# A change to a kernel

A Trainium2 kernel in raw Bass. Each change is traced through the code before it is run; then its result is given, and at the end why.

## The inputs

The reference program's inputs, by name, type and shape:

~~~text
L0_attn_x: float32 [1, 2048, 128]
L0_attn_kernel: float32 [3, 16, 128, 64]
L0_attn_WO: float32 [1, 1024, 128]
L0_ffn_W1: float32 [512, 128]
L0_ffn_b1: float32 [512]
L0_ffn_W2: float32 [128, 512]
L0_ffn_b2: float32 [128]
L1_attn_qkv_w: float32 [3072, 128]
L1_attn_out_w: float32 [128, 1024]
L1_attn_bias_p: float32 [16, 1, 1]
L1_attn_bias_a: float32 [16, 1, 1]
L1_attn_rope_freqs: float32 [32]
L1_ffn_Wr: float32 [128, 8]
L1_ffn_br: float32 [8]
L1_ffn_ln_g: float32 [128]
L1_ffn_ln_b: float32 [128]
L1_ffn_W1: float32 [8, 128, 512]
L1_ffn_b1: float32 [8, 512]
L1_ffn_W2: float32 [8, 512, 128]
L1_ffn_b2: float32 [8, 128]
~~~

## The kernel

This version passes the check below. Parts that the changes do not touch are left out, as marked.

~~~python
import concourse.bass as bass
from concourse import mybir
from contextlib import ExitStack
F32 = mybir.dt.float32
F16 = mybir.dt.float16
BF16 = mybir.dt.bfloat16
ALU = mybir.AluOpType
ACT = mybir.ActivationFunctionType
AX = mybir.AxisListType
P = 128
D = 128
S = 2048
H = 16
DH = 64
NT = S // P
QC = 512
NC = S // QC
NCH = H * NC
NS = NT // 2
FF = 512
FT = FF // P
NE = 8
LN_EPS = 1e-05
PEAK_MIN = 1e-15
MAXROW = P
RING = 6
LAG = 2
ROUND = 12582912.0
LINE = 2 * S
# ... lines 30 to 36 stand in the diff
    def sb(self, name, shape, dt=F32):
        return self.ctx.enter_context(self.nc.sbuf_tensor(name, shape, dt))
    def ps(self, name, shape, dt=F32):
        return self.ctx.enter_context(self.nc.psum_tensor(name, shape, dt))
    def sem(self, name):
        return self.ctx.enter_context(self.nc.semaphore(name))
def flat(ap):
    return ap.rearrange("p a b -> p (a b)")
def constants_stage(nc, k, x):
    with ExitStack() as ctx:
        m = Memory(nc, ctx)
        zeroed, made, loaded = m.sem("c_zeroed"), m.sem("c_made"), m.sem("c_loaded")
        block = ctx.enter_context(nc.Block())
        @block.sync
        def _(sp):
            sp.dma_start(k.x[:, :, :], x.rearrange("a (t p) m -> p (a t) m", p=P)).then_inc(loaded, 16)
            sp.wait_ge(loaded, 16)
        @block.gpsimd
        def _(pool):
            nc.gpsimd.memset(k.ident[:, :], 0.0).then_inc(zeroed, 1)
            nc.gpsimd.memset(k.ones[:, :], 1.0)
            pool.wait_ge(zeroed, 1)
            nc.gpsimd.affine_select(out=k.ident[:, :], in_=k.ident[:, :], compare_op=ALU.not_equal, fill=1.0,
                                    base=0, pattern=[[-1, P]], channel_multiplier=1).then_inc(made, 1)
            pool.wait_ge(made, 1)
            nc.gpsimd.tensor_copy(k.ident16[:, :], k.ident[:, :])
def layernorm_stage(nc, k, tag, src, dst, dstT, affine=None):
    with ExitStack() as ctx:
        m = Memory(nc, ctx)
        stats, mv = m.sb(tag + "stats", [P, NT, 6]), m.sb(tag + "mv", [P, NT, 2])
        std, rstd = m.sb(tag + "std", [P, NT]), m.sb(tag + "rstd", [P, NT])
        tp = m.ps(tag + "tp", [P, 4, 4, P])
        stats_done, mv_done, var_done = m.sem(tag + "stats_done"), m.sem(tag + "mv_done"), m.sem(tag + "var_done")
        std_done, rstd_done, tile_done = m.sem(tag + "std_done"), m.sem(tag + "rstd_done"), m.sem(tag + "tile_done")
        turned, copied, scaled = m.sem(tag + "turned"), m.sem(tag + "copied"), m.sem(tag + "scaled")
        block = ctx.enter_context(nc.Block())
        @block.vector
        def _(ve):
            for t in range(NT):
                nc.vector.bn_stats(stats[:, t, :], src[:, t, :]).then_inc(stats_done, 1)
            for t in range(NT):
                ve.wait_ge(stats_done, t + 1)
                nc.vector.bn_aggr(mv[:, t, :], stats[:, t, :]).then_inc(mv_done, 1)
            ve.wait_ge(mv_done, NT)
            nc.vector.tensor_scalar(std[:, :], mv[:, :, 1], LN_EPS, None, ALU.add).then_inc(var_done, 1)
            ve.wait_ge(std_done, 1)
            nc.vector.reciprocal(rstd[:, :], std[:, :]).then_inc(rstd_done, 1)
            ve.wait_ge(rstd_done, 1)
            if affine is not None:
                ve.wait_ge(affine[2], 32)
            for t in range(NT):
                ins = nc.vector.tensor_scalar(dst[:, t, :], src[:, t, :], mv[:, t, 0:1], rstd[:, t:t + 1],
                                              ALU.subtract, ALU.mult)
                if affine is None:
                    ins.then_inc(tile_done, 1)
                else:
                    gain, shift, _ = affine
                    ins.then_inc(scaled, 1)
                    ve.wait_ge(scaled, 2 * t + 1)
                    nc.vector.tensor_tensor(dst[:, t, :], dst[:, t, :], gain, ALU.mult).then_inc(scaled, 1)
                    ve.wait_ge(scaled, 2 * t + 2)
                    nc.vector.tensor_tensor(dst[:, t, :], dst[:, t, :], shift, ALU.add).then_inc(tile_done, 1)
        @block.tensor
        def _(pe):
            for t in range(NT):
                pe.wait_ge(tile_done, t + 1)
                nc.tensor.transpose(tp[:, t // 4, t % 4, :], dst[:, t, :], k.ident[:, :]).then_inc(turned, 1)
        @block.scalar
        def _(act):
            act.wait_ge(var_done, 1)
            nc.scalar.activation(std[:, :], std[:, :], ACT.Sqrt).then_inc(std_done, 1)
            for g in range(4):
                act.wait_ge(turned, 4 * g + 4)
                nc.scalar.activation(dstT[:, 4 * g * P:4 * (g + 1) * P], flat(tp[:, g, :, :]), ACT.Copy)\
                   .then_inc(copied, 1)
def ternary_ffn_stage(nc, k, W1, b1, W2, b2, gate):
    with ExitStack() as ctx:
        m = Memory(nc, ctx)
        w = m.sb("tf_w", [P, 2, FF])
        mag = m.sb("tf_mag", [P, 2, FF])
        part, scale = m.sb("tf_part", [P, 2]), m.sb("tf_scale", [P, 2])
# ... lines 118 to 123 left out
        loaded, mags, summed, scaled = m.sem("tf_loaded"), m.sem("tf_mags"), m.sem("tf_summed"), m.sem("tf_scaled")
        chain, turned, copied = m.sem("tf_chain"), m.sem("tf_turned"), m.sem("tf_copied")
        up, act_done, down, gated = m.sem("tf_up"), m.sem("tf_act"), m.sem("tf_down"), m.sem("tf_gated")
# ... lines 127 to 136 left out
        def _(act):
# ... lines 138 to 140 left out
            for i in range(2):
                act.wait_ge(turned, i + 1)
                nc.scalar.activation(wT[:, i, :], ps[:, 1 + i, :], ACT.Copy).then_inc(copied, 1)
            for j in range(FT):
                for c in range(NC):
                    n = NC * j + c
                    act.wait_ge(up, n + 1)
                    nc.scalar.activation(hT[:, j, c * QC:(c + 1) * QC], ps[:, n % 4, :], ACT.Gelu,
                                         bias=bias1[:, j:j + 1]).then_inc(act_done, 1)
            for g in range(NT // 4):
                act.wait_ge(down, g + 1)
                nc.scalar.activation(flat(gate[:, 4 * g:4 * g + 4, :]), ps[:, 4 + g, :], ACT.Silu).then_inc(gated, 1)
        @block.vector
        def _(ve):
# ... lines 155 to 161 left out
            for i in range(2):
                link(nc.vector.reduce_sum(part[:, i:i + 1], mag[:, i, :], AX.X))
            ve.wait_ge(summed, 1)
            link(nc.vector.tensor_scalar(scale[:, :], ps[:, 0, 0:2], 1.0 / (FF * D), 1e-08, ALU.mult, ALU.max))
            link(nc.vector.tensor_scalar(above[:, :], scale[:, :], 0.5, None, ALU.mult))
            link(nc.vector.tensor_scalar(below[:, :], scale[:, :], -0.5, None, ALU.mult))
            for i in range(2):
# ... lines 169 to 172 left out
                nc.vector.tensor_tensor(t[:, i, :], t[:, i, :], w[:, i, :], ALU.add).then_inc(scaled, 1)
        @block.tensor
        def _(pe):
            pe.wait_ge(chain, 2)
            nc.tensor.matmul(ps[:, 0, 0:2], k.ones[:, 0:P], part[:, :], start=True, stop=True).then_inc(summed, 1)
            for i in range(2):
                pe.wait_ge(scaled, i + 1)
                for j in range(FT):
                    last = nc.tensor.transpose(ps[:, 1 + i, j * P:(j + 1) * P], t[:, i, j * P:(j + 1) * P],
                                               k.ident[:, :])
                last.then_inc(turned, 1)
            pe.wait_ge(copied, 2)
            for j in range(FT):
                for c in range(NC):
                    n = NC * j + c
                    if n >= 4:
                        pe.wait_ge(act_done, n - 3)
                    nc.tensor.matmul(ps[:, n % 4, :], wT[:, 0, j * P:(j + 1) * P], k.xnT[:, c * QC:(c + 1) * QC],
                                     start=True, stop=True).then_inc(up, 1)
            pe.wait_ge(act_done, FT * NC)
            for q in range(NT):
# ... lines 194 to 197 left out
                last = nc.tensor.matmul(o, k.ones[0:1, 0:P], bias2[:, :], start=False, stop=True)
                if q % 4 == 3:
                    last.then_inc(down, 1)
# ... lines 201 to 205 left out
def start_weight_loads(nc, k, w, W, Wo, loaded):
    with nc.Block() as block:
        @block.sync
        def _(sp):
# ... lines 210 to 212 left out
            for half in range(2):
                sp.dma_start(k.wo[half * DH:(half + 1) * DH, :, :],
                             Wo[0].rearrange("(d h) m -> d h m", h=H)).then_inc(loaded, 16)
def turn_weights_stage(nc, k, w, Wqkv, Wo):
    with ExitStack() as ctx:
# ... lines 218 to 222 left out
        loaded, loaded_o, turned, copied = m.sem("tw_loaded"), m.sem("tw_loaded_o"), m.sem("tw_turned"), m.sem("tw_copied")
# ... lines 224 to 231 left out
        def _(pe):
            pe.wait_ge(loaded, 16)
            for g in range(NG):
# ... lines 235 to 238 left out
                for q in range(4):
                    t = 4 * g + q
                    src = raw[:, t, :] if t < NW else out2[:, t - NW, :, :].rearrange("p a d -> p (a d)")
                    last = nc.tensor.transpose(ps[:, g % 8, q, :], src, k.ident[:, :])
                last.then_inc(turned, 1)
        @block.scalar
        def _(act):
            for g in range(NG):
# ... lines 247 to 251 left out
                else:
                    dst = flat(k.wo[:, n - NW:n - NW + 4, :])
                nc.scalar.activation(dst, flat(ps[:, g % 8, :, :]), ACT.Copy).then_inc(copied, 1)
# ... lines 255 to 257 left out
def rope_stage(nc, k, table, freqs):
    with ExitStack() as ctx:
# ... lines 260 to 263 left out
        loaded, counted, chain, reduced, done_ = (m.sem("rp_loaded"), m.sem("rp_counted"), m.sem("rp_chain"),
                                                  m.sem("rp_reduced"), m.sem("rp_done"))
# ... lines 266 to 275 left out
        def _(ve):
# ... lines 277 to 286 left out
            for i in range(2):
                quarter = 0.25 if i == 0 else 0.0
                r = table[:, i, :]
                link(nc.vector.tensor_scalar(turns[:, :], ang[:, :], 0.15915494309189535, quarter, ALU.mult, ALU.add))
                link(nc.vector.tensor_scalar(turns[:, :], turns[:, :], ROUND, ROUND, ALU.add, ALU.subtract))
                for j, part in enumerate(TWO_PI_PARTS):
                    link(nc.vector.scalar_tensor_tensor(r, turns[:, :], -part, ang[:, :] if j == 0 else r,
                                                        ALU.mult, ALU.add))
                if i == 0:
                    link(nc.vector.tensor_scalar(r, r, HALF_PI, None, ALU.add))
# ... lines 297 to 302 left out
def bias_stage(nc, k, bias_p, bias_a):
    with ExitStack() as ctx:
# ... lines 305 to 308 left out
        loaded, counted, chain, ready = m.sem("bs_loaded"), m.sem("bs_counted"), m.sem("bs_chain"), m.sem("bs_ready")
        logged, biased, stored = m.sem("bs_logged"), m.sem("bs_biased"), m.sem("bs_stored")
# ... lines 311 to 324 left out
        def _(ve):
# ... lines 326 to 331 left out
            link(nc.vector.reciprocal(unit[:, :], k.sscale[0:H, :]))
# ... lines 333 to 341 left out
        def _(act):
# ... lines 343 to 345 left out
            nc.scalar.activation(dist[:, :], dist[:, :], ACT.Ln, scale=a[:, 0:1], bias=k.ones[0:H, 0:1])\
               .then_inc(logged, 1)
def qkv_stage(nc, k, layer, w, softmax_scale, rope=None, weights=None):
    rotate = rope is not None
    with ExitStack() as ctx:
        m = Memory(nc, ctx)
        g = f"q{layer}_"
# ... lines 353 to 357 left out
        NB = 4
# ... lines 359 to 362 left out
        chain, turned, peaked = m.sem(g + "chain"), m.sem(g + "turned"), m.sem(g + "peaked")
        job, high, low, stored = m.sem(g + "job"), m.sem(g + "high"), m.sem(g + "low"), [m.sem(g + "stored0"), m.sem(g + "stored1")]
        wready, scaled = m.sem(g + "wready"), m.sem(g + "scaled")
        prod, rot = m.sem(g + "prod"), m.sem(g + "rot")
# ... lines 367 to 380 left out
        def _(ve):
# ... lines 382 to 397 left out
            link(nc.vector.reciprocal(inv[:, :], bc[:, :]))
# ... lines 399 to 408 left out
            nc.vector.tensor_scalar(flat(k.wo[:, :, :]), flat(k.wo[:, :, :]), bc[:, 2:3], None, ALU.mult)
# ... lines 410 to 431 left out
                    if j == len(pairs) - 1:
                        rotated_low(j)
                    continue
                n = NV + j
                b = (j // 2) % 2
                if j // 2 >= 2:
                    ve.wait_ge(stored[b], 32 * (j // 4))
                ve.wait_ge(high, n + 1)
                sl = slice(half * 1024, (half + 1) * 1024)
                nc.vector.tensor_tensor(ol[:, b, sl], ps[:, n % NB, :], oh[:, b, sl], ALU.subtract).then_inc(low, 1)
        @block.scalar
        def _(act):
            for n in range(NV):
                act.wait_ge(job, n + 1)
                nc.scalar.activation(k.va[:, n, 0:512], ps[:, n % NB, 0:512], ACT.Copy).then_inc(high, 1)
            for j, (pr, i, half) in enumerate(pairs):
                n = NV + j
                b = (j // 2) % 2
                if j // 2 >= 2:
                    act.wait_ge(stored[b], 32 * (j // 4))
                if rotate:
                    act.wait_ge(rot, j + 1)
                    src = t1[:, j % 2, :]
                else:
                    act.wait_ge(job, n + 1)
                    src = ps[:, n % NB, :]
                nc.scalar.activation(oh[:, b, half * 1024:(half + 1) * 1024], src, ACT.Copy).then_inc(high, 1)
        if rotate:
            @block.gpsimd
            def _(pool):
                for j in range(len(pairs)):
                    pool.wait_ge(prod, 2 * j + 2)
                    nc.gpsimd.tensor_tensor(t1[:, j % 2, :], t1[:, j % 2, :], t2[:, j % 2, :], ALU.add)\
                      .then_inc(rot, 1)
        @block.tensor
        def _(pe):
            pe.wait_ge(scaled, 1)
            nc.tensor.transpose(ps[0:3, 0, 0:P], bc[:, :], k.ident[:, :]).then_inc(turned, 1)
            pe.wait_ge(scaled, 2)
            nc.tensor.matmul(ps[:, 1, 0:3], k.ones[0:3, 0:P], diag[:, :], start=True, stop=True).then_inc(peaked, 1)
            pe.wait_ge(wready, 1)
            for n in range(NV):
                if n >= NB:
                    pe.wait_ge(low, n - NB + 1)
                    pe.wait_ge(high, n - NB + 1)
                for c in range(2):
                    last = nc.tensor.matmul(ps[:, n % NB, c * 512:(c + 1) * 512], k.xnT[:, n * P:(n + 1) * P],
                                            w[:, 2, c * 512:(c + 1) * 512], start=True, stop=True)
                last.then_inc(job, 1)
            pe.wait_ge(wready, 5 if rotate else 3)
            for j, (pr, i, half) in enumerate(pairs):
                if rotate:
                    if j == 0:
                        pe.wait_ge(low, NV)
                        pe.wait_ge(high, NV)
                    if j >= 2:
                        pe.wait_ge(prod, 2 * (j - 1))
                    for c in range(2):
                        q0 = half * 1024 + c * 512
                        for u, mat in enumerate((w, wsw)):
                            last = nc.tensor.matmul(ps[:, 2 * (j % 2) + u, c * 512:(c + 1) * 512],
                                                    mat[:, i, pr * P:(pr + 1) * P], k.xnT[:, q0:q0 + 512],
                                                    start=True, stop=True)
                    last.then_inc(job, 1)
                    continue
                n = NV + j
                pe.wait_ge(low, n - NB + 1)
                pe.wait_ge(high, n - NB + 1)
                for c in range(2):
                    q0 = half * 1024 + c * 512
                    last = nc.tensor.matmul(ps[:, n % NB, c * 512:(c + 1) * 512], w[:, i, pr * P:(pr + 1) * P],
                                            k.xnT[:, q0:q0 + 512], start=True, stop=True)
                last.then_inc(job, 1)
def attention_stage(nc, k, layer, bias=False):
    with ExitStack() as ctx:
        m = Memory(nc, ctx)
        g = f"a{layer}_"
        qh, ql = m.sb(g + "qh", [P, 2 * S], F16), m.sb(g + "ql", [P, 2 * S], F16)
        kh, kl = m.sb(g + "kh", [P, 2 * S], F16), m.sb(g + "kl", [P, 2 * S], F16)
        lower = m.sb(g + "lower", [P, P], F16)
# ... lines 512 to 518 stand in the diff
        st = m.ps(g + "st", [P, 2, 2 * QC])
        jb = m.ps(g + "jb", [P, 2 * QC])
        ov = m.ps(g + "ov", [P, QC])
        xb = m.ps(g + "xb", [P, QC])
# ... lines 523 to 528 stand in the diff
        row_ready, row_done = m.sem(g + "row_ready"), m.sem(g + "row_done")
# ... lines 530 to 536 stand in the diff
        block = ctx.enter_context(nc.Block())
        def summed_by(step):
            n, s = divmod(step, NS)
            return pool_adds * n + min(max(1, s), pool_adds)
        @block.sync
        def _(sp):
            for h in range(H):
                if h >= 1:
                    sp.wait_ge(loaded, 16 * loads * h)
                if h >= 2:
                    sp.wait_ge(st_read, NS * NC * (h - 1))
                at = slice((h % 2) * S, (h % 2 + 1) * S)
                pr, half = h // 2, slice((h % 2) * DH, (h % 2 + 1) * DH)
                for low in (slice(0, DH), slice(DH, P)):
                    sp.dma_start(qh[low, at], k.qk_high[0, pr][half, :]).then_inc(loaded, 16)
                    sp.dma_start(kh[low, at], k.qk_high[1, pr][half, :]).then_inc(loaded, 16)
                    sp.dma_start(ql[low, at], k.qk_low[0, pr][half, :]).then_inc(loaded, 16)
                    sp.dma_start(kl[low, at], k.qk_low[1, pr][half, :]).then_inc(loaded, 16)
                if bias:
                    sp.dma_start(tab[:, h % 2, :], k.bias_rows(h)).then_inc(loaded, 16)
        @block.tensor
        def _(pe):
            def maxima(n, j):
                if j == 0 and n % NC == 0:
                    pe.wait_ge(loaded, 16 * loads * (n // NC + 1))
                if NJ * n + j >= 1:
                    pe.wait_ge(max_done, NJ * n + j)
                base = (n // NC % 2) * S
                q0 = base + (n % NC) * QC + (j // 2) * P
                k0 = base + (j % 2) * 2 * QC
                nc.tensor.matmul(jb[:, 0:QC], qh[0:DH, q0:q0 + P], kh[0:DH, k0:k0 + QC], start=True, stop=True)
                nc.tensor.matmul(jb[:, QC:2 * QC], qh[DH:P, q0:q0 + P], kh[DH:P, k0 + QC:k0 + 2 * QC],
# ... lines 569 to 576 stand in the diff
                last.then_inc(row_ready, 1)
            def scores(n, s):
                step = NS * n + s
                base = (n // NC % 2) * S
                q0 = base + (n % NC) * QC
                if s == 0:
                    pe.wait_ge(row_done, n + 1)
                if step >= 2:
                    pe.wait_ge(st_read, step - 1)
                for r, (keys, queries) in enumerate(((kh, qh), (kh, ql), (kl, qh), (lower, rows))):
                    for t in range(2):
                        half = slice(t * DH, (t + 1) * DH)
                        k0 = base + (2 * s + t) * P
                        w = lower[half, :] if r == 3 else keys[half, k0:k0 + P]
                        x = rows[half, n % 2, :] if r == 3 else queries[half, q0:q0 + QC]
                        last = nc.tensor.matmul(st[:, step % 2, t * QC:(t + 1) * QC], w, x,
                                                start=(r == 0), stop=(r == 3))
                last.then_inc(st_ready, 1)
            def values(n, s):
                step = NS * n + s
                pe.wait_ge(exp_done, step + 1)
                if s == 0 and n >= 1:
                    pe.wait_ge(ov_saved, n)
                h = n // NC
                for t in range(2):
                    last = nc.tensor.matmul(ov[t * DH:(t + 1) * DH, :], k.va[:, 2 * s + t, h * DH:(h + 1) * DH],
# ... lines 603 to 626 stand in the diff
                maxima(0, j)
            row(0)
            for j in range(NJ):
                maxima(1, j)
            def ahead(n, s):
# ... lines 632 to 641 stand in the diff
                for s in range(NS):
                    step = NS * n + s
                    if bias:
                        if step + 1 < NCH * NS:
                            scores(*divmod(step + 1, NS))
                        ahead(n, s)
                        between(n, s)
                    elif s % 2 == 0:
                        ahead(n, s)
                        scores(n, s)
                        scores(n, s + 1)
                        ahead(n, s + 1)
                        between(n, s + 1)
                    if s % 2 == 0 and step >= LAG:
                        values(*divmod(step - LAG, NS))
# ... lines 657 to 664 stand in the diff
                act.wait_ge(merged, n + 1)
                if n >= 1:
                    act.wait_ge(row_ready, n)
                nc.scalar.activation(m4w[:, :, 0:DH + 1:DH], m4[:, :].unsqueeze(2).broadcast_to([P, 4, 2]), ACT.Copy,
                                     scale=1.0 / MAXROW).then_inc(m4_done, 1)
            def row(n):
                act.wait_ge(row_ready, n + 1)
                nc.scalar.activation(rows[:, n % 2, :], xb[:, :], ACT.Copy).then_inc(row_done, 1)
            def exponent(n, s):
                step = NS * n + s
                r = step % RING
                if bias:
                    act.wait_ge(added, step + 1)
                    nc.scalar.activation(prob[:, r, :], prob[:, r, :], ACT.Exp, scale=k.sscale[:, 0:1])\
                       .then_inc(exp_done, 1)
                else:
                    act.wait_ge(st_ready, step + 1)
                    if step >= RING:
                        act.wait_ge(pv_done, step - RING + 1)
                        act.wait_ge(summed, summed_by(step - RING))
                    nc.scalar.activation(prob[:, r, :], st[:, step % 2, :], ACT.Exp, scale=k.sscale[:, 0:1])\
                       .then_inc(exp_done, 1)
# ... lines 687 to 694 stand in the diff
            for n in range(NCH):
                for s in range(NS):
# ... lines 697 to 707 stand in the diff
                ve.wait_ge(max_ready, NJ * n + j + 1)
                if bias:
                    c0 = 2 * QC + (n % NC) * QC + (j // 2) * P - (j % 2) * 2 * QC
                    nc.vector.tensor_tensor_reduce(
                        out=junk[:, :], in0=jb[:, :], in1=tab[:, n // NC % 2, c0:c0 + 2 * QC][:, ::-1], scale=1.0,
                        scalar=-3.0e38, op0=ALU.add, op1=ALU.max, accum_out=mx[:, j // 2, j % 2:j % 2 + 1])\
                      .then_inc(max_done, 1)
                else:
                    nc.vector.reduce_max(mx[:, j // 2, j % 2:j % 2 + 1], jb[:, :], AX.X).then_inc(max_done, 1)
            def merge(n):
                ve.wait_ge(max_done, NJ * n + NJ)
                if n >= 1:
                    ve.wait_ge(m4_done, n)
                nc.vector.tensor_reduce(m4[:, :], mx[:, :, :], AX.X, ALU.max).then_inc(merged, 1)
                ve.wait_ge(merged, n + 1)
            def add_bias(n, s):
                step = NS * n + s
                ve.wait_ge(st_ready, step + 1)
                if step >= RING:
                    ve.wait_ge(pv_done, step - RING + 1)
                    ve.wait_ge(summed, summed_by(step - RING))
                c0 = S - QC + 2 * s * P - (n % NC) * QC
                first = tab[:, n // NC % 2, c0:c0 + QC]
                window = bass.AP(first.tensor, first.offset, [first.ap[0], [P, 2], [1, QC]])
# ... lines 732 to 745 stand in the diff
            for j in range(NJ):
                maxima(0, j)
            merge(0)
            for j in range(NJ):
                maxima(1, j)
            for n in range(NCH):
                if n + 1 < NCH:
                    merge(n + 1)
                for s in range(NS):
                    if bias:
# ... lines 756 to 767 stand in the diff
            for piece in pieces:
                nc.gpsimd.memset(piece, 0.0).then_inc(zeroed, 1)
# ... lines 770 to 779 stand in the diff
                    first = prob[:, (step - 1) % RING, :] if s == 1 else t
                    if s >= 2:
                        pool.wait_ge(summed, pool_adds * n + s - 1)
# ... lines 783 to 788 stand in the diff
        prod, summed, stored = m.sem(f"m{layer}_prod"), m.sem(f"m{layer}_sum"), m.sem(f"m{layer}_stored")
        block = ctx.enter_context(nc.Block())
        @block.vector
        def _(ve):
            for t in range(NT):
                nc.vector.tensor_tensor(k.acc[:, t, :], k.acc[:, t, :], gate[:, t, :], ALU.mult).then_inc(prod, 1)
            for t in range(NT):
                ve.wait_ge(prod, t + 1)
                nc.vector.tensor_tensor(k.x[:, t, :], k.x[:, t, :], k.acc[:, t, :], ALU.add).then_inc(summed, 1)
        if out is not None:
            @block.sync
            def _(sp):
                o = out.rearrange("a (t p) m -> p (a t) m", p=P)
                for q in range(4):
                    sp.wait_ge(summed, 4 * q + 4)
                    sp.dma_start(o[:, 4 * q:4 * q + 4, :], k.x[:, 4 * q:4 * q + 4, :]).then_inc(stored, 16)
                sp.wait_ge(stored, 64)
def experts_stage(nc, k, t):
    with ExitStack() as outer:
        mo = Memory(nc, outer)
        nT = mo.sb("ex_nT", [D, S])
        onehot = mo.sb("ex_onehot", [P, NT, NE])
        oneT, oneT16 = mo.sb("ex_oneT", [NE, S]), mo.sb("ex_oneT16", [NE, S], F16)
        prob = mo.sb("ex_prob", [P, NT])
        w1, w2 = mo.sb("ex_w1", [D, NE, FF]), mo.sb("ex_w2", [P, FT, NE, D])
        gain, shift = mo.sb("ex_gain", [P, D]), mo.sb("ex_shift", [P, D])
        affine_loaded, weights_loaded = mo.sem("ex_affine_loaded"), mo.sem("ex_weights_loaded")
        def start_loads(sp):
            sp.dma_start(gain[:, :], t["L1_ffn_ln_g"].partition_broadcast(P)).then_inc(affine_loaded, 16)
            sp.dma_start(shift[:, :], t["L1_ffn_ln_b"].partition_broadcast(P)).then_inc(affine_loaded, 16)
            sp.dma_start(w1[:, :, :], t["L1_ffn_W1"].rearrange("e m f -> m e f")).then_inc(weights_loaded, 16)
            for j in range(FT):
                sp.dma_start(w2[:, j, :, :], t["L1_ffn_W2"][:, j * P:(j + 1) * P, :].rearrange("e f d -> f e d"))\
                  .then_inc(weights_loaded, 16)
        router_stage(nc, k, t, onehot, oneT, oneT16, prob, start_loads)
        layernorm_stage(nc, k, "n2_", k.xn, k.acc, nT, affine=(gain[:, :], shift[:, :], affine_loaded))
        expert_products_stage(nc, k, t, nT, onehot, oneT, oneT16, prob, w1, w2, weights_loaded)
def router_stage(nc, k, t, onehot, oneT, oneT16, prob, start_loads):
    with ExitStack() as ctx:
        m = Memory(nc, ctx)
        wr, br = m.sb("rt_w", [D, NE]), m.sb("rt_b", [1, NE])
        logit, rank = m.sb("rt_logit", [P, NT, NE]), m.sb("rt_rank", [P, NT, NE])
        ranki = m.sb("rt_ranki", [P, NT, NE], mybir.dt.int32)
        e, top = m.sb("rt_e", [P, NT, NE]), m.sb("rt_top", [P, NT])
        ps = m.ps("rt_ps", [P, NT, NE])
        tp = m.ps("rt_tp", [NE, 4, 512])
        loaded, made, counted, chain = m.sem("rt_loaded"), m.sem("rt_made"), m.sem("rt_counted"), m.sem("rt_chain")
        shifted, exped, chosen, turned, copied = (m.sem("rt_shifted"), m.sem("rt_exped"), m.sem("rt_chosen"),
                                                  m.sem("rt_turned"), m.sem("rt_copied"))
        block = ctx.enter_context(nc.Block())
        @block.sync
        def _(sp):
            sp.dma_start(wr[:, :], t["L1_ffn_Wr"]).then_inc(loaded, 16)
            sp.dma_start(br[:, :], t["L1_ffn_br"].rearrange("(a e) -> a e", a=1)).then_inc(loaded, 16)
            start_loads(sp)
        @block.gpsimd
        def _(pool):
            nc.gpsimd.iota(ranki[:, :, :], pattern=[[0, NT], [-1, NE]], base=NE, channel_multiplier=0)\
              .then_inc(counted, 1)
        @block.tensor
        def _(pe):
            pe.wait_ge(loaded, 32)
            for q in range(NT):
                nc.tensor.matmul(ps[:, q, :], k.xnT[:, q * P:(q + 1) * P], wr[:, :], start=(q == 0), stop=False,
                                 skip_group_check=True)
                last = nc.tensor.matmul(ps[:, q, :], k.ones[0:1, 0:P], br[:, :], start=False, stop=True,
                                        skip_group_check=True)
            last.then_inc(made, 1)
            pe.wait_ge(chosen, 1)
            for q in range(NT):
                last = nc.tensor.transpose(tp[:, q // 4, (q % 4) * P:(q % 4 + 1) * P], onehot[:, q, :], k.ident[:, :])
            last.then_inc(turned, 1)
        @block.vector
        def _(ve):
            done = 0
            def link(ins):
                nonlocal done
                done += 1
                ins.then_inc(chain, 1)
                ve.wait_ge(chain, done)
# ... lines 869 to 881 left out
            link(nc.vector.tensor_reduce(prob[:, :], e[:, :, :], AX.X, ALU.add))
            link(nc.vector.reciprocal(prob[:, :], prob[:, :]))
        @block.scalar
        def _(act):
# ... lines 886 to 888 left out
            for c in range(4):
                nc.scalar.activation(oneT[:, c * 512:(c + 1) * 512], tp[:, c, :], ACT.Copy).then_inc(copied, 1)
                nc.scalar.activation(oneT16[:, c * 512:(c + 1) * 512], tp[:, c, :], ACT.Copy).then_inc(copied, 1)
def expert_products_stage(nc, k, t, nT, onehot, oneT, oneT16, prob, w1, w2, weights_loaded):
    with ExitStack() as ctx:
# ... lines 894 to 896 left out
        room = flat(k.va[:, :, :])
        masked = room[:, 0:2 * NE * QC].rearrange("p (b e q) -> p b e q", b=2, e=NE)
        hT = room[:, 2 * NE * QC:2 * (NE + FT) * QC].rearrange("p (b j q) -> p b j q", b=2, j=FT)
        mk = m.ps("ep_mk", [P, 2, QC])
        up = m.ps("ep_up", [P, 2, QC])
        dn = m.ps("ep_dn", [P, 2, 512])
        bb = m.ps("ep_bb", [P, 512])
        loaded, picked, spread, maskd = m.sem("ep_loaded"), m.sem("ep_picked"), m.sem("ep_spread"), m.sem("ep_masked")
        up_done, relu_done, dn_done, sum_done = m.sem("ep_up"), m.sem("ep_relu"), m.sem("ep_dn"), m.sem("ep_sum")
        biased, chain, gated = m.sem("ep_biased"), m.sem("ep_chain"), m.sem("ep_gated")
        y = k.acc
# ... lines 908 to 913 left out
        def _(pe):
            pe.wait_ge(picked, 1)
            def masks(c):
                for e in range(NE):
# ... lines 918 to 920 left out
                    nc.tensor.matmul(mk[:, n % 2, :], pick[:, e, :], oneT16[:, c * QC:(c + 1) * QC],
# ... lines 922 to 925 left out
            for c in range(NC):
                pe.wait_ge(maskd, NE * (c + 1))
                for j in range(FT):
# ... lines 929 to 931 left out
                    nc.tensor.matmul(up[:, n % 2, :], b1[:, j * P:(j + 1) * P], oneT[:, c * QC:(c + 1) * QC],
                                     start=True, stop=False)
                    for e in range(NE):
                        last = nc.tensor.matmul(up[:, n % 2, :], w1[:, e, j * P:(j + 1) * P], masked[:, c % 2, e, :],
                                                start=False, stop=(e == NE - 1))
                    last.then_inc(up_done, 1)
                if c + 1 < NC:
                    masks(c + 1)
                pe.wait_ge(relu_done, FT * (c + 1))
                for q in range(4):
# ... lines 942 to 945 left out
                    for half in range(2):
                        for j in range(FT):
                            last = nc.tensor.matmul(
# ... lines 949 to 951 left out
                    last.then_inc(dn_done, 1)
        @block.vector
        def _(ve):
            nc.vector.tensor_copy(pick[:, :, :], k.ident[0:NE, 0:NE].unsqueeze(2).broadcast_to([NE, NE, P]))\
              .then_inc(picked, 1)
            def mask(c):
                for e in range(NE):
                    n = NE * c + e
                    ve.wait_ge(spread, n + 1)
                    nc.vector.tensor_tensor(masked[:, c % 2, e, :], mk[:, n % 2, :], nT[:, c * QC:(c + 1) * QC],
# ... lines 962 to 964 left out
            for c in range(NC):
                if c + 1 < NC:
# ... lines 967 to 969 left out
                for q in range(4):
# ... lines 971 to 974 left out
                    for e in range(NE):
                        ve.wait_ge(chain, done)
                        ins = nc.vector.scalar_tensor_tensor(
                            y[:, n, :], dn[:, e // 4, (e % 4) * D:(e % 4 + 1) * D], onehot[:, n, e:e + 1],
                            y[:, n, :], ALU.mult, ALU.add)
# ... lines 980 to 985 left out
        def _(act):
            for c in range(NC):
# ... lines 988 to 993 left out
            for n in range(NT):
                act.wait_ge(sum_done, n + 1)
                nc.scalar.activation(k.gate[:, n, :], y[:, n, :], ACT.Silu, scale=prob[:, n:n + 1]).then_inc(gated, 1)
class Shared:
    pass
def build(nc, t, out):
    with ExitStack() as ctx:
# ... lines 1001 to 1003 left out
        k.room = m.sb("room", [P, RING * 2 * QC])
        k.xn = k.room[:, 0:NT * D].rearrange("p (t d) -> p t d", d=D)
        k.xnT = k.room[:, NT * D:NT * D + S]
        k.acc = m.sb("acc", [P, NT, D])
        k.gate = m.sb("gate", [P, NT, D])
        k.va = m.sb("va", [P, NT, H * DH])
        k.wo = m.sb("wo", [P, H, D])
        k.sscale = m.sb("sscale", [P, 1])
        k.ident, k.ident16 = m.sb("ident", [P, P]), m.sb("ident16", [P, P], F16)
        k.ones = m.sb("ones", [P, P])
# ... lines 1014 to 1035 left out
        attention_stage(nc, k, 1, bias=True)
# ... lines 1037 to 1055 left out
~~~

## The check

Each version is built for the chip and then run in the instruction-level simulator with its race detector on. The run must end, and the outputs must be finite and agree with the reference within bounds. A version can fail by a data race, a semaphore race, a deadlock, NaN or inf, wrong values, a read of memory that it has not written, or a refusal by the build. The simulator fills memory that was never written with NaN and refuses most reads of bytes that still belong to an earlier tile.

## Change 1, to the kernel above

~~~diff
--- before.py
+++ after.py
@@ -30,7 +30,7 @@
 BW = S - P + S - QC + QC
 AHEAD = 2
 NJ = 8
-ROW_STEP, OUT_STEPS = 5, (3, 7)
+SUM_STEP, ROW_STEP, OUT_STEP = (3, 4), (5, 2), (7, 6)
 class Memory:
     def __init__(self, nc, ctx):
         self.nc, self.ctx = nc, ctx
@@ -512,7 +512,7 @@
         rows = m.sb(g + "rows", [P, 2, QC], F16)
         m4w = m.sb(g + "m4w", [P, 4, P], F16)
         mx, m4 = m.sb(g + "mx", [P, 4, 2]), m.sb(g + "m4", [P, 4])
-        rs = m.sb(g + "rs", [P, 2, 2])
+        rs = m.sb(g + "rs", [P, 4])
         total = m.sb(g + "total", [P, 2, 2 * QC])
         osb = m.sb(g + "osb", [P, QC])
         prob = k.room[:, :].rearrange("p (r w) -> p r w", r=RING)
@@ -523,6 +523,7 @@
         if bias:
             tab = m.sb(g + "tab", [P, 2, BW])
             junk = m.sb(g + "junk", [P, 2 * QC], BF16)
+            part = m.sb(g + "part", [P, QC])
         ones_set, loaded = m.sem(g + "ones_set"), m.sem(g + "loaded")
         max_ready, max_done = m.sem(g + "max_ready"), m.sem(g + "max_done")
         merged, m4_done = m.sem(g + "merged"), m.sem(g + "m4_done")
@@ -530,7 +531,9 @@
         st_ready, exp_done, added = m.sem(g + "st_ready"), m.sem(g + "exp_done"), m.sem(g + "added")
         zeroed, summed, folded = m.sem(g + "zeroed"), m.sem(g + "summed"), m.sem(g + "folded")
         pv_done, ov_saved = m.sem(g + "pv_done"), m.sem(g + "ov_saved")
-        proj_ready, proj_done, rs_done = m.sem(g + "proj_ready"), m.sem(g + "proj_done"), m.sem(g + "rs_done")
+        sum_ready, rs_done = m.sem(g + "sum_ready"), m.sem(g + "rs_done")
+        proj_ready, proj_done, accumulated = m.sem(g + "proj_ready"), m.sem(g + "proj_done"), m.sem(g + "accumulated")
+        sum_step, row_step, out_step = SUM_STEP[layer], ROW_STEP[layer], OUT_STEP[layer]
         st_read = added if bias else exp_done
         loads = 8 + (1 if bias else 0)
         pool_adds = NS - 1
@@ -569,8 +572,10 @@
                                  start=True, stop=True).then_inc(max_ready, 1)
             def row(n):
                 pe.wait_ge(m4_done, n + 1)
-                if n >= 2:
-                    pe.wait_ge(proj_done, 2 * (n - 2) + 1)
+                if bias and n >= 3:
+                    pe.wait_ge(proj_done, n - 2)
+                if not bias and n >= 2:
+                    pe.wait_ge(rs_done, n - 1)
                 for t in range(4):
                     last = nc.tensor.matmul(xb[:, t * P:(t + 1) * P], m4w[:, t, :], k.ident16[:, :],
                                             start=True, stop=True)
@@ -603,24 +608,22 @@
                                             prob[:, step % RING, t * QC:(t + 1) * QC],
                                             start=(s == 0), stop=(s == NS - 1))
                 last.then_inc(pv_done, 1)
-            def project(n, e):
-                if e == 0:
-                    pe.wait_ge(ov_saved, n + 1)
-                    pe.wait_ge(folded, n + 1)
-                    pe.wait_ge(row_done, n + 1)
-                    if n >= 1:
-                        pe.wait_ge(proj_done, 2 * n)
-                else:
-                    pe.wait_ge(row_done, min(n + 3, NCH))
-                    pe.wait_ge(proj_done, 2 * n + 1)
-                for t in range(2):
-                    q = (2 * e + t) * P
-                    nc.tensor.matmul(xb[:, 2 * P + t:2 * P + t + 1], total[:, n % 2, q:q + P], k.ones[:, 0:1],
-                                     start=(t == 0), stop=True, skip_group_check=True)
-                for t in range(2):
-                    q = (2 * e + t) * P
-                    last = nc.tensor.matmul(xb[:, t * P:(t + 1) * P], osb[:, q:q + P], k.wo[:, n // NC, :],
-                                            start=False, stop=True, skip_group_check=True)
+            def sums(n):
+                pe.wait_ge(folded, n + 1)
+                pe.wait_ge(row_done, min(n + (3 if bias else 2), NCH))
+                if n >= 1:
+                    pe.wait_ge(proj_done, n)
+                for q in range(4):
+                    last = nc.tensor.matmul(xb[:, q:q + 1], total[:, n % 2, q * P:(q + 1) * P], k.ones[:, 0:1],
+                                            start=(q == 0), stop=True, skip_group_check=True)
+                last.then_inc(sum_ready, 1)
+            def project(n):
+                pe.wait_ge(ov_saved, n + 1)
+                pe.wait_ge(rs_done, n + 1)
+                pe.wait_ge(row_done, min(n + 3, NCH))
+                for q in range(4):
+                    last = nc.tensor.matmul(xb[:, q * P:(q + 1) * P], osb[:, q * P:(q + 1) * P], k.wo[:, n // NC, :],
+                                            start=True, stop=True)
                 last.then_inc(proj_ready, 1)
             pe.wait_ge(ones_set, 2)
             for j in range(NJ):
@@ -632,10 +635,12 @@
                 if n + AHEAD < NCH:
                     maxima(n + AHEAD, s)
             def between(n, s):
-                if s == ROW_STEP and n + 1 < NCH:
+                if s == row_step and n + 1 < NCH:
                     row(n + 1)
-                if s in OUT_STEPS and n >= 1:
-                    project(n - 1, OUT_STEPS.index(s))
+                if s == sum_step and n >= 1:
+                    sums(n - 1)
+                if s == out_step and n >= 1:
+                    project(n - 1)
             if bias:
                 scores(0, 0)
             for n in range(NCH):
@@ -657,8 +662,8 @@
                         values(*divmod(step - LAG + 1, NS))
             for s in range(NS - LAG, NS):
                 values(NCH - 1, s)
-            for e in range(2):
-                project(NCH - 1, e)
+            sums(NCH - 1)
+            project(NCH - 1)
         @block.scalar
         def _(act):
             def divide_maxima(n):
@@ -687,8 +692,16 @@
             def copy_out(n):
                 act.wait_ge(pv_done, NS * (n + 1))
                 if n >= 1:
-                    act.wait_ge(proj_ready, 2 * n)
+                    act.wait_ge(proj_ready, n)
                 nc.scalar.activation(osb[:, :], ov[:, :], ACT.Copy).then_inc(ov_saved, 1)
+            def scale(n):
+                act.wait_ge(proj_ready, n + 1)
+                if n >= 1:
+                    act.wait_ge(accumulated, n)
+                for q in range(4):
+                    last = nc.scalar.activation(part[:, q * P:(q + 1) * P], xb[:, q * P:(q + 1) * P], ACT.Copy,
+                                                scale=rs[:, q:q + 1])
+                last.then_inc(proj_done, 1)
             act.wait_ge(ones_set, 2)
             divide_maxima(0)
             row(0)
@@ -697,11 +710,15 @@
                     exponent(n, s)
                     if s == (0 if bias else 1) and n >= 1:
                         copy_out(n - 1)
-                    if s == 2 and n + 1 < NCH:
+                    if s == (0 if bias else 2) and n + 1 < NCH:
                         divide_maxima(n + 1)
-                    if s == ROW_STEP and n + 1 < NCH:
+                    if s == row_step and n + 1 < NCH:
                         row(n + 1)
+                    if bias and s == out_step and n >= 1:
+                        scale(n - 1)
             copy_out(NCH - 1)
+            if bias:
+                scale(NCH - 1)
         @block.vector
         def _(ve):
             def maxima(n, j):
@@ -732,14 +749,16 @@
                 p = prob[:, step % RING, :].rearrange("p (t q) -> p t q", t=2)
                 x = st[:, step % 2, :].rearrange("p (t q) -> p t q", t=2)
                 nc.vector.tensor_tensor(p[:, :, ::-1], x[:, :, ::-1], window, ALU.add).then_inc(added, 1)
-            def invert(n, e):
-                ve.wait_ge(proj_ready, 2 * n + e + 1)
-                nc.vector.reciprocal(rs[:, e, :], xb[:, 2 * P:2 * P + 2]).then_inc(rs_done, 1)
-            def accumulate(n, e):
-                ve.wait_ge(rs_done, 2 * n + e + 1)
-                for t in range(2):
-                    a = k.acc[:, (n % NC) * 4 + 2 * e + t, :]
-                    last = nc.vector.scalar_tensor_tensor(a, xb[:, t * P:(t + 1) * P], rs[:, e, t:t + 1], a,
+            def invert(n):
+                ve.wait_ge(sum_ready, n + 1)
+                if n >= 1:
+                    ve.wait_ge(proj_done, n)
+                nc.vector.reciprocal(rs[:, :], xb[:, 0:4]).then_inc(rs_done, 1)
+            def accumulate(n):
+                ve.wait_ge(proj_ready, n + 1)
+                for q in range(4):
+                    a = k.acc[:, (n % NC) * 4 + q, :]
+                    last = nc.vector.scalar_tensor_tensor(a, xb[:, q * P:(q + 1) * P], rs[:, q:q + 1], a,
                                                           ALU.mult, ALU.add)
                 last.then_inc(proj_done, 1)
             ve.wait_ge(ones_set, 2)
@@ -756,12 +775,13 @@
                         add_bias(n, s)
                     if n + AHEAD < NCH:
                         maxima(n + AHEAD, s)
-                    if s in OUT_STEPS and n >= 1:
-                        invert(n - 1, OUT_STEPS.index(s))
-                        accumulate(n - 1, OUT_STEPS.index(s))
-            for e in range(2):
-                invert(NCH - 1, e)
-                accumulate(NCH - 1, e)
+                    if s == sum_step and n >= 1:
+                        invert(n - 1)
+                    if not bias and s == out_step and n >= 1:
+                        accumulate(n - 1)
+            invert(NCH - 1)
+            if not bias:
+                accumulate(NCH - 1)
         @block.gpsimd
         def _(pool):
             pieces = (flat(m4w[:, :, :]), lower[:, :], flat(k.acc[:, :, :]))
@@ -770,10 +790,16 @@
             pool.wait_ge(zeroed, len(pieces))
             nc.gpsimd.memset(lower[0:1, :], -float(MAXROW)).then_inc(ones_set, 1)
             nc.gpsimd.memset(lower[DH:DH + 1, :], -float(MAXROW)).then_inc(ones_set, 1)
+            def add_part(n):
+                pool.wait_ge(proj_done, n + 1)
+                if n >= NC:
+                    pool.wait_ge(accumulated, n - NC + 1)
+                a = flat(k.acc[:, (n % NC) * 4:(n % NC + 1) * 4, :])
+                nc.gpsimd.tensor_tensor(a, a, part[:, :], ALU.add).then_inc(accumulated, 1)
             for n in range(NCH):
                 t = total[:, n % 2, :]
                 if n >= 2:
-                    pool.wait_ge(proj_ready, 2 * (n - 1))
+                    pool.wait_ge(sum_ready, n - 1)
                 for s in range(1, pool_adds + 1):
                     step = NS * n + s
                     pool.wait_ge(exp_done, step + 1)
@@ -783,6 +809,10 @@
                     nc.gpsimd.tensor_tensor(t, first, prob[:, step % RING, :], ALU.add).then_inc(summed, 1)
                 pool.wait_ge(summed, pool_adds * (n + 1))
                 nc.gpsimd.tensor_tensor(t[:, 0:QC], t[:, 0:QC], t[:, QC:2 * QC], ALU.add).then_inc(folded, 1)
+                if bias and n >= 1:
+                    add_part(n - 1)
+            if bias:
+                add_part(NCH - 1)
 def combine_stage(nc, k, layer, gate, out=None):
     with ExitStack() as ctx:
         m = Memory(nc, ctx)
~~~

### Trace

1. Hunks in order.
- Constants: per-layer tuples `SUM_STEP`, `ROW_STEP`, `OUT_STEP`; layer 0 (no bias) has 3/5/7, layer 1 (bias) has 4/2/6.
- `rs` becomes [P,4]; `part` [P,QC] is added when bias.
- Semaphores `sum_ready` and `accumulated` are added; `proj_ready` and `proj_done` now count once per chunk.
- PE: `row` gets new waits; `sums` (four columns `xb[:, 0:4]`) and `project` (the whole of `xb`) replace the half projections; `between` and the tail follow.
- ACT: `copy_out` waits `proj_ready, n`; `scale` writes `part`; `divide_maxima` moves to s=0 for bias.
- DVE: `invert` and `accumulate` work per chunk, the latter only without bias.
- Pool: `add_part` adds `part` into `k.acc`; the wait on `total` becomes `sum_ready, n - 1`.

2. Bank `xb`, layer 0. PE order is row(0), row(1) in chunk 0, then in chunk n: sums(n-1), row(n+1), project(n-1). In chunk 1, sums(0) waits `row_done` 2, so ACT has copied row(1). row(2) waits `rs_done` 1, so the reciprocal has read the sums before they are overwritten. project(0) waits `row_done` 3, so row(2) is copied. In chunk 2, sums(1) waits `proj_done` 1, so accumulate(0) has read the bank. Chunk 63 has no row; project(62) overwrites the sums columns. Is that read closed? `pe.wait_ge(rs_done, n + 1)` = 63 orders it after invert(62). Tail: sums(63) waits `proj_done` 63, project(63) waits `rs_done` 64.

3. Bank `xb`, layer 1. Order in chunk n is row(n+1), sums(n-1), project(n-1). row(2) in chunk 1 has no wait on `proj_done`; could it overwrite row(1) before ACT copies it? `scores(1,0)` was issued before it at the end of chunk 0 and waited `row_done` 2. row(3) waits `proj_done` 1, which scale(0) gives after its four reads. sums(0) waits `row_done` min(3,64)=3. Middle, chunk 10: row(11) waits 9 = scale(8); sums(9) waits `row_done` 12 and `proj_done` 9; project(9) waits `rs_done` 10. Chunk 63: sums(62) asks 64 rows, which exist. No pair of engines is left on the bank unordered.

4. PSUM bits. In `sums`, only q=0 has start; the Trainium skill on PSUM says such a matmul clears the bits of the whole bank on its quadrants and that a later one without the flag overwrites where the bit is clear. Columns 1 to 3 are distinct, M=128 covers all four quadrants, so they overwrite. In `project`, each q starts its own column range with a single matmul; clearing bits does not clear the finished data. `total` is indexed to 4*128=512, the folded half.

5. `rs`. Without bias DVE writes then reads it with no direct wait on `rs_done`. accumulate(n) waits `proj_ready` n+1, and PE issued project(n) only after `rs_done` n+1, so the order arrives through PE. The next write, invert(n+1), waits `proj_done` n+1. With bias that same count comes from `scale`, the reader on ACT. `proj_done` has one incrementing engine per layer, so no mixed increments.

6. `k.acc` without bias: accumulate(4) reads what accumulate(0) wrote. invert(4) waits `proj_done` 4 ahead of it on DVE, which includes accumulate(3). The initial memset is covered by `zeroed` 3 and `ones_set` 2.

7. `k.acc` and `part` with bias. add_part(0) waits `proj_done` 1; `part` was written by scale(0), whose last instruction increments. scale(1) waits `accumulated` 1, the end of add_part(0). add_part(4) waits `accumulated` 1: add_part(0), same rows, finished. add_part(63) waits 60 = add_part(59). Width is 4*128=512=QC. DVE no longer touches the accumulator here. The first four additions meet the memset by `zeroed`, waited on by Pool itself.

8. `total`. Pool in chunk n waits `sum_ready` n-1, that is sums(n-2), the last reader of slot n%2. For n=2 it waits 1, given in chunk 1. sums itself waited `folded`, so the fold of that slot is also before the new write.

9. `osb`. copy_out(n) waits `proj_ready` n, project(n-1) finished reading; project(n) waits `ov_saved` n+1. At the end copy_out(63) waits 63, given in chunk 63.

10. Deadlock, bias, chunk n. ACT at s=0: exponent, copy_out(n-1) (needs values(n-1,7), issued by PE at s=0), then divide_maxima(n+1), needing `merged` n+2 from DVE's merge at the chunk start and `row_ready` n+1 from the chunk before. PE at s=2 needs `m4_done` n+2 for row(n+1): available. For n=0, merge(1) follows maxima(1,*), and `row_ready` 1 is given before. PE at s=4 needs `folded` n and `row_done` n+2; ACT row(n+1) stands at s=2 and needs scores(n,2) and PE's row(n+1), both already issued. DVE's invert stands after maxima(n+2,4), which PE issues before sums. PE at s=6 needs `ov_saved` n and `rs_done` n, both behind it.

11. Pool's place: can add_part hold up the ring? After fold(n) it waits scale(n-1), at ACT s=6 of chunk n; fold(n) already needed exponent(n,7), later in ACT order. scale(n-1) waits `accumulated` n-1, add_part(n-2), after fold(n-1) and needing scale(n-2). The chain goes back one chunk each time, no cycle. add_bias(n,6) needs `summed` 7n+1, after add_part(n-2) only.

12. Deadlock, layer 0. At s=3 PE needs fold(n-1), with exponent(n-1,7) already fed. At s=5 it needs `rs_done` n; invert follows maxima(n+2,3), issued earlier. At s=7 it needs row(n+1) on ACT, after exponent(n,5), whose scores are issued. Tail of layer 1: PE sums(63), DVE invert(63), PE project(63), ACT copy_out then scale(63) waiting `accumulated` 63, given in Pool's chunk 63.

13. `rows` and `m4w`. ACT row(n+1) at s=2 follows exponent(n,2), hence all scores of n-1, before writing their slot. `m4w` is rewritten after `row_ready, n`; moving to s=0 keeps that wait.

14. Legality. `ACT.Copy` with a [P,1] fp32 scale from SBUF and a PSUM source: the Trainium skill on ScalarE allows scale as a per-partition pointer. Pool's `tensor_tensor` touches only SBUF. Space grows 2 KiB. The printed persistent and attention buffers come to roughly 202 KiB of 208 KiB; other live buffers in left-out lines are not visible, so the sum cannot be closed.

15. Values: with bias, acc + xb*rs in two instructions instead of one; same mathematics, sums taken before scaling. All four q columns of `rs` are matched to their own query tile.

16. Weighing. No fault found. The riskiest access is PE's row(n+1) over `xb` in layer 1 while scale may still read, closed by `pe.wait_ge(proj_done, n - 2)`. Residual risk is the unseen space total and the builder's view of the scale operand. The forecast is that the version passes.

Verdict before the run: it passes the check (chance of passing: 89 in 100).

### Result

The version passed the check. It also gave the right result on a Trainium2 chip.

## Why change 1 passed

A near version deadlocked:

~~~text
DeadlockException: Deadlock detected!
simulate(): machine quiescent with 5 timeline(s) still parked — deadlock:
  Core 0: PE is stuck at I-10263 (EventSemaphore, just before kernel.py:617): a0_row_done (Sem143) is 64 and must be >= 65. Everything found on this core that adds to it has run; ACT I-12777 (Activation, kernel.py:677) is the last in program order.
  Core 0: SP is stuck at I-16107 (EventSemaphore, just after kernel.py:557): barrier_Pool_Activation_PE_DVE_SP_release (Sem97) is 0 and must be >= 1. PL I-16110 (EventSemaphore) would add 4, but comes 1 instruction after I-16109, where PL is stuck; 11 more instructions would add to it.
[cut]
~~~

From that version to this one:

~~~diff
--- before.py
+++ after.py
@@ -611,5 +611,5 @@
             def sums(n):
                 pe.wait_ge(folded, n + 1)
-                pe.wait_ge(row_done, min(n + 3, NCH) if bias else n + 2)
+                pe.wait_ge(row_done, min(n + (3 if bias else 2), NCH))
                 if n >= 1:
                     pe.wait_ge(proj_done, n)
~~~

The easiest place to break is the end of layer 0. PE takes one row slot per chunk, so `a0_row_done` is added to only by ACT's `row(n)`, for n from 0 to `NCH - 1` = 63. It therefore stops at 64.

`sums(n)` must not overwrite `xb` before the newest row there has been copied. In layer 0 it runs before `row(n + 2)` is issued, so it asks for n + 2 rows. Inside the loop its largest argument is 62, which asks for 64. The tail call `sums(NCH - 1)` has n = 63 and would ask for 65. `pe.wait_ge(row_done, min(n + (3 if bias else 2), NCH))` caps this at 64. In layer 1 the order is row, sums, project, so the count is n + 3, also capped.

The near version had `min(n + 3, NCH) if bias else n + 2`. Python applies the cap only to the bias branch. Its message shows PE stuck with `a0_row_done` at 64 and needing 65, and ACT I-12777 as the last increment. The wait belongs to `sums(63)`: no other printed wait on that semaphore asks for 65. SP stands at the block barrier as a consequence.

The deciding rule comes from the code's own counts, and the message confirms it.

The trace in hindsight. The forecast was right. No step about ordering, counts or values is false; only step 14's word "printed" is loose. Steps 2 and 3 decided it by following `xb` through both orders, and steps 10 and 12 followed the waits. The trace did not test the one count that the near version breaks: step 2 gives the layer 0 tail as "sums(63) waits `proj_done` 63", and never works out its `row_done` count, min(65, 64) = 64. Step 3 did apply the cap, but for layer 1 at `sums(62)`. Step 12 left the layer 0 tail out. Step 14 rested on left-out lines: the printed allocations come to about 193.5 KiB, and its roughly 202 KiB includes 8 KiB for `k.x`, whose allocation is not printed; the result settles both of its doubts, the space total and the scale operand.

To carry over. When a loop's wait counts ahead of its own index and the same function is also called after the loop, work out the count for that last call in each layer or branch and compare it with the total number of increments. Check that a `min` covers both arms of a conditional expression.
